# A change to a kernel

A Trainium2 kernel in Tile for eight cores. Each change is traced through the code before it is run; then its result is given, and at the end why.

## The inputs

From the reference program:

~~~python
kernel_name = 'mk_vit_tower_d1_tok_img768_r4_a7be16'
~~~

The reference program's inputs, by name, type and shape, before any split over the cores:

~~~text
x: bfloat16 [64, 3, 224, 224]
L0_tok_ln1_g: bfloat16 [768]
L0_tok_ln1_b: bfloat16 [768]
L0_tok_W: bfloat16 [768, 192]
L0_tok_b: bfloat16 [192]
L0_tok_ln2_g: bfloat16 [192]
L0_tok_ln2_b: bfloat16 [192]
L0_attn_w_qkv: bfloat16 [576, 192]
L0_attn_b_qkv: bfloat16 [576]
L0_attn_w_proj: bfloat16 [192, 192]
L0_attn_b_proj: bfloat16 [192]
L0_ffn_ln1_g: bfloat16 [192]
L0_ffn_ln1_b: bfloat16 [192]
L0_ffn_in_w: bfloat16 [576, 192]
L0_ffn_in_b: bfloat16 [576]
L0_ffn_out_w: bfloat16 [192, 192]
L0_ffn_out_b: bfloat16 [192]
L0_ffn_mlp_w1: bfloat16 [192, 768]
L0_ffn_mlp_b1: bfloat16 [768]
L0_ffn_mlp_w2: bfloat16 [768, 192]
L0_ffn_mlp_b2: bfloat16 [192]
L0_ffn_ln2_g: bfloat16 [192]
L0_ffn_ln2_b: bfloat16 [192]
L0_ffn_gate_w: bfloat16 [4, 192]
L0_ffn_gate_b: bfloat16 [4]
L0_ffn_exp_w1: bfloat16 [4, 192, 768]
L0_ffn_exp_b1: bfloat16 [4, 768]
L0_ffn_exp_w2: bfloat16 [4, 768, 192]
L0_ffn_exp_b2: bfloat16 [4, 192]
~~~

## The kernel

This version passes the check below.

~~~python
from itertools import chain
from concourse import mybir
from concourse.masks import make_identity
F32 = mybir.dt.float32
BF = mybir.dt.bfloat16
ALU = mybir.AluOpType
ACTF = mybir.ActivationFunctionType
NG = 2
NT = 7
P = 112
D = 192
GC = NT * P
EPS = 1e-5
LO, HI = 1e-30, 1e30
CHUNKS = ((0, 4), (4, 3))
def input_shard_spec():
    return {"x": (("core_a", "core_b", "hbm"), None, None, None)}
class Kern:
    def __init__(self, tc, ins, outs):
        self.tc, self.nc, self.ins, self.out = tc, tc.nc, ins, outs[0]
    def tile(self, shape, dt, name):
        return self.const.tile(shape, dt, name=name)
    def padded(self, shape, name, ones=False, eng=None):
        t = self.tile(shape, BF, name)
        flat = t[96:128].rearrange("p a b c -> p (a b c)" if len(shape) == 4 else "p a b -> p (a b)" if len(shape) == 3 else "p a b c d -> p (a b c d)")
        (eng or self.nc.vector).memset(flat.bitcast(F32), 0.0)
        if ones:
            flat = t[96:97, 1].rearrange("p a b -> p (a b)") if len(shape) == 4 else t[96:97, 1]
            (eng or self.nc.vector).memset(flat.bitcast(mybir.dt.uint32), 0x3F803F80)
        return t
    def mm(self, shape, dt, name):
        return self.pmm.tile(shape, dt, name=name, tag="mm")
    def load_x(self, g, X):
        for b in range(4):
            for wh in range(2):
                for c in range(3):
                    src = self.ins["x"][4 * g + b, c, :, wh * P:wh * P + P].rearrange("(h q) w -> h q w", q=16)
                    lo = 56 * wh + 14 * b
                    turn = (self.nc.sync, self.nc.gpsimd, self.nc.sync, self.nc.gpsimd, self.nc.sync, self.nc.scalar)
                    eng = (self.nc.gpsimd if c == 1 else self.nc.sync) if g else self.nc.gpsimd if b and 3 * wh + c == 4 else turn[3 * wh + c]
                    eng.dma_start(out=X[lo:lo + 14, g, c], in_=src)
    def row_bcast(self, name, n=P):
        t = self.tile([n, D], BF, name=f"bc_{name}")
        self.nc.gpsimd.dma_start(out=t[:], in_=self.ins[name][None, :].to_broadcast([n, D]))
        return t
    def setup_a(self):
        nc, ins = self.nc, self.ins
        self.wtg = self.hp.tile([128, 2, 6, D], BF, name="wtg", tag="hT")
        wt = self.wtg[:, 0]
        nc.scalar.dma_start(out=wt.rearrange("r (ph c) e -> r ph c e", ph=2),
                            in_=ins["L0_tok_W"][:, :].rearrange("(ph r c) e -> r ph c e", ph=2, c=3))
        self.g1 = self.tile([128, 6], BF, "g1")
        self.b1 = self.tile([128, 6], BF, "b1")
        for t, n in ((self.g1, "L0_tok_ln1_g"), (self.b1, "L0_tok_ln1_b")):
            nc.scalar.dma_start(out=t[:].rearrange("r (ph c) -> r ph c", ph=2),
                                in_=ins[n][:].rearrange("(ph r c) -> r ph c", ph=2, c=3))
        self.ident = self.tile([128, 128], BF, "ident")
        make_identity(nc, self.ident[:])
        self.ones = self.tile([128, 128], BF, "ones")
        nc.vector.memset(self.ones[:], 1.0)
        self.mhalf = self.tile([P, NT], F32, "mhalf")
        nc.vector.memset(self.mhalf[:], -0.5)
        self.eps = self.tile([P, 1], F32, "eps")
        nc.vector.memset(self.eps[:], EPS)
        junk = self.tile([P, 1], F32, "junk")
        nc.scalar.activation(out=junk[:], in_=self.eps[:], func=ACTF.Sqrt)
    def setup(self):
        nc, ins = self.nc, self.ins
        wt, wg, g1, b1 = self.wtg[:, 0], self.wtg[:, 1], self.g1, self.b1
        nc.vector.tensor_tensor(out=wg, in0=wt, in1=g1[:].unsqueeze(2).to_broadcast([128, 6, D]), op=ALU.mult)
        b1bc = self.work.tile([128, 6, P], BF, name="b1bc", tag="xk")
        nc.vector.tensor_copy(out=b1bc[:], in_=b1[:].unsqueeze(2).to_broadcast([128, 6, P]))
        ps = self.mm([128, 2, D], F32, "ps_c")
        for i in range(6):
            nc.tensor.matmul(ps[:, 0, :], lhsT=self.ones[:], rhs=wg[:, i, :], start=i == 0, stop=i == 5)
        for i in range(6):
            nc.tensor.matmul(ps[:P, 1, :], lhsT=b1bc[:, i, :], rhs=wt[:, i, :], start=i == 0, stop=i == 5)
        cs = self.tmp.tile([128, D], F32, name="cs")
        nc.scalar.mul(cs[:], ps[:, 0, :], 1.0 / 768)
        self.wc = self.tile([128, 6, D + 1], BF, "wc")
        nc.vector.tensor_tensor(out=self.wc[:, :, 0:D], in0=wg, in1=cs[:].unsqueeze(1).to_broadcast([128, 6, D]), op=ALU.subtract)
        nc.vector.memset(self.wc[:, :, D:D + 1], 1.0)
        self.cbc = self.tile([P, D], F32, "cbc")
        nc.vector.tensor_copy(out=self.cbc[:], in_=ps[:P, 1, :])
        hot = self.mm([128, 512], F32, "hot")
        rhs = self.wtg[:].rearrange("p a b c -> p (a b c)")
        for i in range(14):
            nc.tensor.matmul(hot[:], lhsT=self.ones[:], rhs=rhs[:, 0:512], start=True, stop=True)
        self.turn = 0
        self.wqk = [self.padded([128, 2, 2, 12, 16], f"wqk{l}") for l in range(2)]
        self.wv = [self.padded([128, 2, 12, 16], f"wv{l}") for l in range(2)]
        self.wpt = [self.padded([128, 2, D], f"wpt{l}") for l in range(2)]
        self.xTs = [self.padded([128, 2, GC], f"xT{i}", True, None if i < 2 else nc.gpsimd) for i in range(3)]
        self.ks = [self.padded([128, 2, GC], f"k{i}", eng=nc.gpsimd if i == 0 else None) for i in range(2)]
        for i, t in enumerate(self.ks):
            (nc.vector if i else nc.gpsimd).memset(t[96:97].rearrange("p a b -> p (a b)").bitcast(mybir.dt.uint32), 0x3F803F80)
        self.recs = self.tile([128, 2 * NG * 4, 2, 12], F32, "recs")
        self.qm = [self.xp.tile([128, 2, 6, GC], BF, name="qm0", tag="X")]
        self.zt = self.tile([128, 294], BF, "zt")
        nc.gpsimd.memset(self.zt[:96].bitcast(F32), 0.0)
        nc.gpsimd.memset(self.zt[96:128].bitcast(mybir.dt.uint32), 0xC300C300)
    def pads(self):
        nc = self.nc
        self.aTs = [self.padded([128, 2, NT * 2, 56], f"aT{i}", True, nc.gpsimd) for i in range(2)]
        self.gw = self.padded([128, 2, 4], "gw", eng=nc.gpsimd)
        self.w1 = self.padded([128, 2, 5, 768], "w1", eng=nc.gpsimd)
        self.tri = self.tile([P, NT, 4, 4], F32, "tri")
        nc.gpsimd.memset(self.tri[:], 0.0)
        for e in range(1, 4):
            self.last = nc.gpsimd.memset(self.tri[:, :, e, 0:e], 1.0).ins
    def clear_queries(self, qm):
        for m in range(2):
            self.nc.sync.dma_start(out=qm[:, m].rearrange("p b c -> p (b c)").rearrange("p (r f) -> p r f", f=294),
                                   in_=self.zt[:].unsqueeze(1).to_broadcast([128, 16, 294]))
    def load_attn(self, l):
        nc, ins = self.nc, self.ins
        wq, wp = (("L0_attn_w_qkv", "L0_attn_w_proj"), ("L0_ffn_in_w", "L0_ffn_out_w"))[l - 1]
        stage = self.pp.tile([97, 2112], BF, name=f"stage{l}", tag="pt")
        nat = stage[:96, 0:1152].rearrange("r (a k) -> r a k", a=6)
        natp = stage[:96, 1152:1536].rearrange("r (a k) -> r a k", a=2)
        bt = stage[96:97, 1536:2112]
        nc.sync.dma_start(out=nat, in_=ins[wq][:, :].rearrange("(a r) k -> r a k", r=96))
        nc.sync.dma_start(out=natp, in_=ins[wp][:, :].rearrange("(a r) k -> r a k", r=96))
        return nat, natp, bt
    def load_bias(self, l, loaded):
        nc, ins = self.nc, self.ins
        bq, bp = (("L0_attn_b_qkv", "L0_attn_b_proj"), ("L0_ffn_in_b", "L0_ffn_out_b"))[l - 1]
        eng = nc.gpsimd if l == 1 else nc.sync
        eng.dma_start(out=loaded[2], in_=ins[bq][None, :])
        eng.dma_start(out=self.wpt[l - 1][96:97, 1, :], in_=ins[bp][None, :])
    def setup_attn(self, l, loaded):
        nc = self.nc
        nat, natp, bt = loaded
        copy, small = (nc.scalar.copy, nc.gpsimd) if l == 1 else (nc.vector.tensor_copy, nc.vector)
        wqk, wv, wpt = self.wqk[l - 1], self.wv[l - 1], self.wpt[l - 1]
        order = "k (d h) -> k h d" if l == 1 else "k (h d) -> k h d"
        for kk in range(2):
            ps = self.mm([96, 576], BF, "ps_w")
            for a in range(6):
                nc.tensor.transpose(ps[:, a * 96:(a + 1) * 96], nat[:, a, kk * 96:(kk + 1) * 96], self.ident[:96, :96])
            for s in range(3):
                src = ps[:, s * D:(s + 1) * D].rearrange(order, h=12)
                dst = wv[:96, kk] if s == 2 else wqk[:96, kk, s]
                copy(out=dst, in_=src)
            yield
        for s in range(3):
            src = bt[:, s * D:(s + 1) * D].rearrange(order, h=12)
            dst = wv[96:97, 1] if s == 2 else wqk[96:97, 1, s]
            small.tensor_copy(out=dst, in_=src)
        ps = self.mm([96, 2, D], BF, "ps_wp")
        for kk in range(2):
            for o in range(2):
                nc.tensor.transpose(ps[:, kk, o * 96:(o + 1) * 96], natp[:, o, kk * 96:(kk + 1) * 96], self.ident[:96, :96])
        copy(out=wpt[:96], in_=ps[:])
        yield
    def load_ffn(self):
        nc, ins = self.nc, self.ins
        w1 = self.w1
        w2 = self.tile([128, 5, 6, D], BF, "w2")
        for kk in range(2):
            nc.sync.dma_start(out=w1[:96, kk, 4, :], in_=ins["L0_ffn_mlp_w1"][kk * 96:(kk + 1) * 96, :])
            nc.sync.dma_start(out=w1[:96, kk, 0:4, :], in_=ins["L0_ffn_exp_w1"][:, kk * 96:(kk + 1) * 96, :].rearrange("e k h -> k e h"))
        nc.sync.dma_start(out=w1[96:97, 1, 4, :], in_=ins["L0_ffn_mlp_b1"][None, :])
        nc.sync.dma_start(out=w1[96:97, 1, 0:4, :], in_=ins["L0_ffn_exp_b1"][:, :][None, :, :])
        nc.sync.dma_start(out=w2[:, 4], in_=ins["L0_ffn_mlp_w2"][:, :].rearrange("(m r) e -> r m e", r=128))
        for e in range(4):
            nc.sync.dma_start(out=w2[:, e], in_=ins["L0_ffn_exp_w2"][e].rearrange("(m r) e -> r m e", r=128))
        self.w2 = w2
        self.gn = self.tile([4, D], BF, "gn")
        nc.sync.dma_start(out=self.gn[:], in_=ins["L0_ffn_gate_w"][:, :])
        nc.sync.dma_start(out=self.gw[96:97, 1, :], in_=ins["L0_ffn_gate_b"][None, :])
        self.eb2 = self.tile([4, D], BF, "eb2")
        nc.sync.dma_start(out=self.eb2[:], in_=ins["L0_ffn_exp_b2"][:, :])
        self.mb2 = self.row_bcast("L0_ffn_mlp_b2")
        self.aff = {}
        for k in (1, 2):
            g = self.tile([96, 2, 2], BF, f"aff{k}")
            nc.sync.dma_start(out=g[:, 0, :], in_=ins[f"L0_ffn_ln{k}_g"][:].rearrange("(a r) -> r a", r=96))
            nc.sync.dma_start(out=g[:, 1, :], in_=ins[f"L0_ffn_ln{k}_b"][:].rearrange("(a r) -> r a", r=96))
            self.aff[k] = g
    def setup_ffn(self):
        nc = self.nc
        ps = self.mm([96, 2, 4], BF, "ps_g")
        for kk in range(2):
            nc.tensor.transpose(ps[:, kk, :], self.gn[:, kk * 96:(kk + 1) * 96], self.ident[:4, :4])
        nc.vector.tensor_copy(out=self.gw[:96], in_=ps[:])
        for k, g in tuple(self.aff.items()):
            self.aff[k] = self.tile([96, 2, 2], F32, f"afff{k}")
            nc.vector.tensor_copy(out=self.aff[k][:], in_=g[:])
    def rsqrt(self, out, var, eps, act=False):
        nc = self.nc
        if act:
            nc.scalar.activation(out=out, in_=var, func=ACTF.Sqrt, bias=self.eps[:])
            nc.vector.reciprocal(out=out, in_=out)
            return
        nc.vector.tensor_scalar(out=out, in0=var, scalar1=eps, scalar2=None, op0=ALU.add)
        nc.gpsimd.tensor_tensor(out=out, in0=out, in1=self.mhalf[:, 0:out.shape[-1]], op=ALU.pow)
    def stats(self, src, t0, n, want_var=False, act=False):
        nc = self.nc
        st = self.work.tile([P, 4, 6], F32, name="st", tag="st")
        mv = self.work.tile([P, 4, 2], F32, name="mv", tag="mv", bufs=4)
        for i in range(n):
            nc.vector.bn_stats(out=st[:, i, :], in_=src[:, t0 + i, :])
            nc.vector.bn_aggr(out=mv[:, i, :], in_=st[:, i, :])
        rs = self.work.tile([P, 4], F32, name="rstd", tag="rstd", bufs=4)
        self.rsqrt(rs[:, 0:n], mv[:, 0:n, 1], EPS, act)
        return (mv[:, :, 0], rs) if not want_var else (mv[:, :, 0], rs, mv[:, :, 1])
    def apply(self, dst, d0, src, t0, n, mean, rstd, act=False):
        nc = self.nc
        if act:
            off = self.work.tile([P, 4], F32, name="off", tag="off")
            nc.vector.scalar_tensor_tensor(out=off[:, 0:n], in0=mean[:, 0:n], scalar=-1.0, in1=rstd[:, 0:n], op0=ALU.mult, op1=ALU.mult)
        for i in range(n):
            if act and i % 2:
                nc.scalar.activation(out=dst[:, d0 + i, :], in_=src[:, t0 + i, :], func=ACTF.Identity, scale=rstd[:, i:i + 1], bias=off[:, i:i + 1])
            else:
                nc.vector.tensor_scalar(out=dst[:, d0 + i, :], in0=src[:, t0 + i, :], scalar1=mean[:, i:i + 1],
                                        scalar2=rstd[:, i:i + 1], op0=ALU.subtract, op1=ALU.mult)
    def new_xT(self):
        self.turn += 1
        return self.xTs[self.turn % 3]
    def flip(self, xT, src, s0, t0, n, aff=None, img=False, wide=False):
        nc = self.nc
        for kk in range(2):
            ps = self.psS.tile([96, 4 * P], BF, name="psT", tag="S") if wide else self.mm([96, 4 * P], BF, "psT")
            for i in range(n):
                nc.tensor.transpose(ps[:, i * P:(i + 1) * P], src[:, s0 + i, kk * 96:(kk + 1) * 96], self.ident[:P, :P])
            dst, sp = xT[:96, kk, t0 * P:(t0 + n) * P], ps[:, 0:n * P]
            if img:
                dst = xT[:96, kk, :].rearrange("k (b u h) -> k u b h", b=4, h=14)[:, 2 * t0:2 * (t0 + n)]
                sp = sp.rearrange("k (u b h) -> k u b h", b=4, h=14)
            if aff is None:
                nc.vector.tensor_copy(out=dst, in_=sp)
            else:
                nc.vector.tensor_scalar(out=dst, in0=sp, scalar1=aff[:, 0, kk:kk + 1], scalar2=aff[:, 1, kk:kk + 1],
                                        op0=ALU.mult, op1=ALU.add)
    def pixels(self, g, X, t, s_):
        nc = self.nc
        a = g == 0
        if t == 0:
            s_["ssq"] = self.tile([P, NT], F32, f"ssq{g}")
            s_["y"] = self.big.tile([P, NT, D + 1], F32, name=f"yr{g}", tag="b1")
            s_["Y"] = []
        xs = self.work.tile([P, 768], BF, name="xs", tag="xs", bufs=3)
        (nc.vector if a else nc.gpsimd).tensor_copy(out=xs[:].rearrange("p (a w) -> p a w", w=16),
                                                    in_=X[:, g, :, :, t * 16:(t + 1) * 16].rearrange("p c q w -> p (c q) w"))
        yield
        sq = self.work.tile([P, 768], BF, name="sq", tag="sq", bufs=1)
        nc.scalar.activation(out=sq[:], in_=xs[:], func=ACTF.Square, accum_out=s_["ssq"][:, t:t + 1])
        ps = self.ppo.tile([128, 6, P], BF, name="psX", tag="po")
        for ph in range(2):
            for c in range(3):
                nc.tensor.transpose(ps[:, ph * 3 + c, :], xs[:, c * 256 + ph * 128:c * 256 + (ph + 1) * 128], self.ident[:P, :P])
        yield
        xk = self.work.tile([128, 6, P], BF, name="xk", tag="xk")
        copy = nc.vector.tensor_copy if a or t > 2 else nc.scalar.copy
        copy(out=xk[:], in_=ps[:])
        if a:
            if t in (0, 4):
                s_["Y"].append(self.psS.tile([128, 2, 512], F32, name="Y", tag="S"))
            py = self.quarters(s_["Y"][-1])[:, t % 4, 0:D + 1]
        else:
            py = self.mm([P, D + 1], F32, "py")[:]
        for i in range(6):
            nc.tensor.matmul(py, lhsT=xk[:, i, :], rhs=self.wc[:, i, :], start=i == 0, stop=i == 5)
        yield
        if not a:
            copy(out=s_["y"][:, t, :], in_=py)
        yield
    def pipeline(self, units):
        for i in range(len(units) + 2):
            for d, n in ((0, 1), (1, 1), (2, 1)):
                if 0 <= i - d < len(units):
                    next(units[i - d], None)
            yield
    def quarters(self, Y):
        return Y[:P].rearrange("p a (b f) -> p (a b) f", b=2)
    def variance1(self, s_, yp, t0, n):
        nc = self.nc
        m = self.work.tile([P, NT], F32, name="m", tag="m")
        rs = self.work.tile([P, NT], F32, name="rs", tag="rs")
        nc.vector.tensor_scalar(out=m[:, 0:n], in0=yp[:, 0:n, D], scalar1=1.0 / 768, scalar2=None, op0=ALU.mult)
        nc.vector.tensor_tensor(out=m[:, 0:n], in0=m[:, 0:n], in1=m[:, 0:n], op=ALU.mult)
        nc.vector.scalar_tensor_tensor(out=rs[:, 0:n], in0=s_["ssq"][:, t0:t0 + n], scalar=1.0 / 768, in1=m[:, 0:n], op0=ALU.mult, op1=ALU.subtract)
        return rs
    def scaled(self, s_, yp, rs, t0, n):
        for t in range(t0, t0 + n):
            self.nc.vector.scalar_tensor_tensor(out=s_["y"][:, t, 0:D], in0=yp[:, t - t0, 0:D], scalar=rs[:, t - t0:t - t0 + 1],
                                                in1=self.cbc[:], op0=ALU.mult, op1=ALU.add)
    def gains(self, eng, z, h0, t0, n):
        bc = lambda v: v[:].unsqueeze(1).to_broadcast([P, n, D])
        eng.tensor_tensor(out=z[:, 0:n, :], in0=z[:, 0:n, :], in1=bc(self.g2), op=ALU.mult)
        eng.tensor_tensor(out=h0[:, t0:t0 + n, :], in0=z[:, 0:n, :], in1=bc(self.b2), op=ALU.add)
    def chain_b(self, s_, t0, n, xn, xT):
        h0, y = s_["h0"], s_["y"][:, :, 0:D]
        yp = s_["y"][:, t0:t0 + n]
        rs = self.variance1(s_, yp, t0, n)
        self.rsqrt(rs[:, 0:n], rs[:, 0:n], EPS)
        yield
        self.scaled(s_, yp, rs, t0, n)
        z = self.work.tile([P, 4, D], BF, name="z", tag="z")
        mean, r2 = self.stats(y, t0, n)
        yield
        self.apply(z, 0, y, t0, n, mean, r2)
        self.gains(self.nc.vector, z, h0, t0, n)
        mean, r3 = self.stats(h0, t0, n)
        yield
        self.apply(xn, t0, h0, t0, n, mean, r3)
        yield
        self.flip(xT, xn, t0, t0, n, img=True)
        yield
    def moments(self, src, t0, n):
        nc = self.nc
        st = self.work.tile([P, 4, 6], F32, name="st", tag="st")
        mv = self.work.tile([P, 4, 2], F32, name="mv", tag="mv", bufs=4)
        for i in range(n + 1):
            if i < n:
                nc.vector.bn_stats(out=st[:, i, :], in_=src[:, t0 + i, :])
            if i:
                nc.vector.bn_aggr(out=mv[:, i - 1, :], in_=st[:, i - 1, :])
        rs = self.work.tile([P, 4], F32, name="rstd", tag="rstd", bufs=4)
        nc.scalar.activation(out=rs[:, 0:n], in_=mv[:, 0:n, 1], func=ACTF.Sqrt, bias=self.eps[:])
        return mv, rs
    def chain_a(self, s_, t0, n, xn, xT):
        nc = self.nc
        h0, y = s_["h0"], s_["y"][:, :, 0:D]
        yp = self.quarters(s_["Y"][t0 // 4])
        rs = self.variance1(s_, yp, t0, n)
        nc.scalar.activation(out=rs[:, 0:n], in_=rs[:, 0:n], func=ACTF.Sqrt, bias=self.eps[:])
        yield
        nc.vector.reciprocal(out=rs[:, 0:n], in_=rs[:, 0:n])
        self.scaled(s_, yp, rs, t0, n)
        mv, r2 = self.moments(y, t0, n)
        yield
        nc.vector.reciprocal(out=r2[:, 0:n], in_=r2[:, 0:n])
        z = self.work.tile([P, 4, D], BF, name="z", tag="z")
        self.apply(z, 0, y, t0, n, mv[:, :, 0], r2, True)
        yield
        self.gains(nc.vector, z, h0, t0, n)
        mv, r3 = self.moments(h0, t0, n)
        yield
        nc.vector.reciprocal(out=r3[:, 0:n], in_=r3[:, 0:n])
        self.apply(xn, t0, h0, t0, n, mv[:, :, 0], r3, True)
        s_["rs"] = r3
        yield
        self.flip(xT, xn, t0, t0, n, img=True, wide=True)
        yield
    def qkv(self, l, g, xT, W, s_):
        nc = self.nc
        wqk, wv, wpt = W
        q = self.qkp.tile([96, 2, GC], BF, name=f"q{l}{g}", tag="q")
        k = self.ks[g]
        qm = self.qm[g]
        early = l == 1 and g == 0
        both = l == 1
        v = s_["v"] = self.qkp.tile([P, 4, 2, 12, 17], BF, name=f"v{l}{g}", tag="v")
        nc.gpsimd.memset(v[:, :, :, :, 16:17], 1.0)
        s_.update(k=k, qm=qm, wpt=wpt)
        def bank(odd, shape, name):
            return self.psS.tile(shape, F32, name=name, tag="S") if early and odd else self.mm(shape, F32, name)
        def evac(odd):
            return nc.scalar.copy if both and odd else nc.vector.tensor_copy
        for m in range(2):
            for s in range(2):
                if m and s:
                    early = both = False
                both = both and (early or m == 0)
                for ip in range(2):
                    ps = bank(ip, [96, 392], "psqk")
                    cols = slice(ip * 392, ip * 392 + 392)
                    for kk in range(2):
                        nc.tensor.matmul(ps[:], lhsT=wqk[:, kk, s].rearrange("k h d -> k (h d)")[:, m * 96:(m + 1) * 96],
                                         rhs=xT[:, kk, cols], start=kk == 0, stop=kk == 1)
                    evac(ip)(out=(k if s else q)[:96, m, cols], in_=ps[:])
                    if s or not ip:
                        yield
                if s == 0:
                    for i in range(6):
                        (nc.gpsimd if (i % 2 if early else i > 3) and m == 0 else nc.sync).dma_start(out=qm[16 * i:16 * i + 16, m, i, :], in_=q[16 * i:16 * i + 16, m])
                    yield "half" if m else None
            for b in range(2 * m, 2 * m + 2):
                ps = bank(b % 2, [P, 2, D], "psv")
                for ch in range(2):
                    for kk in range(2):
                        lhs = xT[:, kk, b * 196 + 84 * ch:b * 196 + 84 * ch + P]
                        nc.tensor.matmul(ps[:, ch, :], lhsT=lhs, rhs=wv[:, kk].rearrange("k h d -> k (h d)"), start=kk == 0, stop=kk == 1)
                self.mark = evac(b % 2)(out=v[:, b, :, :, 0:16], in_=ps[:].rearrange("p c (h d) -> p c h d", d=16)).ins
                yield
    def row_max(self, k, qm, b):
        nc = self.nc
        nm = self.work.tile([128, 2, 12], F32, name="nm", tag="nm", bufs=1)
        for m in range(2):
            for qc in range(2):
                for i3 in range(2):
                    S = self.psS.tile([128, 2, 512], F32, name="Sm", tag="S")
                    for j in range(3):
                        i = 3 * i3 + j
                        nc.tensor.matmul(S[:, j // 2, (j % 2) * 196:(j % 2) * 196 + 196], lhsT=qm[:96, m, i, b * 196 + 68 * qc:b * 196 + 68 * qc + 128],
                                         rhs=k[:96, m, b * 196:(b + 1) * 196], start=True, stop=True, skip_group_check=True)
                    for j in range(3):
                        nc.vector.reduce_max(out=nm[:, qc, 6 * m + 3 * i3 + j:6 * m + 3 * i3 + j + 1],
                                             in_=S[:, j // 2, (j % 2) * 196:(j % 2) * 196 + 196], axis=mybir.AxisListType.X)
        nb = self.work.tile([128, 2, 12], BF, name="nb", tag="nb", bufs=1)
        nc.vector.tensor_scalar(out=nb[:], in0=nm[:], scalar1=-1.0, scalar2=None, op0=ALU.mult)
        nt = self.work.tile([12, 196], BF, name="nt", tag="nt", bufs=1)
        for qc in range(2):
            ps = self.mm([12, 128], BF, "pnm")
            nc.tensor.transpose(ps[:], nb[:, qc, :], self.ident[:])
            nc.vector.tensor_copy(out=nt[:, 68 * qc:68 * qc + 128], in_=ps[:])
        for m in range(2):
            nc.sync.dma_start(out=qm[96:97, m, :, b * 196:(b + 1) * 196], in_=nt[6 * m:6 * m + 6, :])
    def core(self, l, g, s_, safe=False):
        nc = self.nc
        k, qm, v = s_["k"], s_["qm"], s_["v"]
        aT = self.aTs[g]
        pos, ats = {}, {}
        def scores(b, m, pr):
            S = self.psS.tile([128, 2, 512], F32, name="S", tag="S")
            for ch in range(2):
                nc.tensor.matmul(S[:P, ch, 0:392], lhsT=k[:, m, b * 196 + 84 * ch:b * 196 + 84 * ch + P],
                                 rhs=qm[:, m, 2 * pr:2 * pr + 2, b * 196:(b + 1) * 196], start=True, stop=True)
            pt = self.pp.tile([P, 2, 392], BF, name="pt", tag="pt")
            nc.scalar.activation(out=pt[:], in_=S[:P, :, 0:392], func=ACTF.Exp, scale=0.25)
            return pt
        def values(b, m, pr, pt):
            if m == 0 and pr == 0:
                pos[b] = self.ppo.tile([128, 2, 12, 17], F32, name="po", tag="po")
            for i in range(2):
                h = 6 * m + 2 * pr + i
                for qc in range(2):
                    for ch in range(2):
                        kn = 84 if ch == 0 else P
                        c0 = i * 196 + 68 * qc
                        nc.tensor.matmul(pos[b][:, qc, h, :], lhsT=pt[:kn, ch, c0:c0 + 128], rhs=v[:kn, b, ch, h, :],
                                         start=ch == 0, stop=ch == 1, skip_group_check=True)
        def normed(b):
            rec = self.recs[:, (2 * l - 2 + g) * 4 + b].unsqueeze(3)
            nc.vector.reciprocal(out=rec, in_=pos[b][:, :, :, 16:17])
            ats[b] = self.work.tile([128, 2, 12, 16], BF, name="at", tag="at")
            nc.vector.tensor_tensor(out=ats[b][:], in0=pos[b][:, :, :, 0:16], in1=rec.to_broadcast([128, 2, 12, 16]), op=ALU.mult)
        def turned(b):
            pt = self.mm([96, 2, 2, 128], BF, "pat")
            for kk in range(2):
                for qc in range(2):
                    nc.tensor.transpose(pt[:, kk, qc, :], ats[b][:, qc].rearrange("p h d -> p (h d)")[:, kk * 96:(kk + 1) * 96], self.ident[:])
            for qc, (u0, u1, c0) in enumerate(((0, 9, 0), (9, 14, 58))):
                nc.vector.tensor_copy(out=aT[:96, :, u0:u1, b * 14:(b + 1) * 14],
                                      in_=pt[:, :, qc, c0:c0 + 14 * (u1 - u0)].rearrange("k a (u h) -> k a u h", h=14))
        pairs = [(b, m, pr) for b, m in ((0, 0), (1, 0), (0, 1), (1, 1), (2, 0), (2, 1), (3, 0), (3, 1)) for pr in range(3)]
        pts, done = {}, []
        for i in range(27):
            if i < 24:
                b, m, pr = pairs[i]
                if safe and m == 0 and pr == 0:
                    self.row_max(k, qm, b)
                pts[i] = scores(*pairs[i])
            if done:
                turned(done.pop())
            if 1 < i < 26:
                b, m, pr = pairs[i - 2]
                values(b, m, pr, pts.pop(i - 2))
                if m == 1 and pr == 2:
                    normed(b)
                    done.append(b)
            yield
    def safe_sums(self):
        nc = self.nc
        flat = self.recs[:].rearrange("p a q h -> p (a q h)")
        ok = self.work.tile([128, 8 * NG * 24], BF, name="ok", tag="xs", bufs=3)
        okp = self.work.tile([128, 1], BF, name="okp", tag="okp", bufs=1)
        nc.vector.tensor_scalar(out=ok[:], in0=flat, scalar1=LO, scalar2=None, op0=ALU.is_gt)
        nc.vector.scalar_tensor_tensor(out=ok[:], in0=flat, scalar=HI, in1=ok[:], op0=ALU.is_lt, op1=ALU.mult)
        nc.vector.tensor_reduce(out=okp[:], in_=ok[:], axis=mybir.AxisListType.X, op=ALU.min)
        ok = self.work.tile([128, 8], BF, name="oks", tag="oks", bufs=1)
        nc.vector.tensor_copy(out=ok[:], in_=okp[:].to_broadcast([128, 8]))
        every = self.work.tile([128, 8, 8], BF, name="every_ok", tag="eok", bufs=1)
        with self.tc.collective(replica_groups=[list(range(8))], shared_outs=[every[:]], sems=1) as cc:
            (recv,) = cc.sems
            cc.remote_dma_broadcast_einops(every[:], ok[:], remote_sem=recv, repeat="R p f -> S p R f")
            cc.wait_inc(recv, 16, acquire=[every[:]])
        return every
    def count(self, every):
        nc = self.nc
        both = self.work.tile([128, 1], F32, name="both", tag="both", bufs=1)
        nc.vector.reduce_sum(out=both[:], in_=every[:, :, 0], axis=mybir.AxisListType.X)
        sums = self.work.tile([128, 1], BF, name="sums", tag="sums", bufs=1)
        nc.vector.tensor_copy(out=sums[:], in_=both[:])
        ps = self.mm([1, 1], F32, "psf")
        nc.tensor.matmul(ps[:], lhsT=sums[:], rhs=self.ones[:, 0:1], start=True, stop=True)
        n = self.work.tile([1, 1], mybir.dt.int32, name="fine", tag="fine", bufs=1)
        nc.vector.tensor_copy(out=n[:], in_=ps[:])
        return n
    def add_proj(self, g, s_, res, out):
        nc = self.nc
        aT, wpt = self.aTs[g], s_["wpt"]
        for t0 in range(0, NT, 2):
            n = min(2, NT - t0)
            ps = self.mm([P, 2, D], F32, "psp")
            for i in range(n):
                t = t0 + i
                for kk in range(2):
                    nc.tensor.matmul(ps[:, i, :], lhsT=aT[:, kk, 2 * t:2 * t + 2, :].rearrange("k u p -> k (u p)"), rhs=wpt[:, kk, :], start=kk == 0, stop=kk == 1)
            nc.vector.tensor_tensor(out=out[:, t0:t0 + n, :], in0=ps[:, 0:n, :], in1=res[:, t0:t0 + n, :], op=ALU.add)
            yield
    def expert(self, e, xT, t0, n, hT=None):
        nc = self.nc
        if hT is None:
            hT = self.hp.tile([128, 6, 4 * P], BF, name="hT", tag="hT")
        N = n * P
        for mp in range(3):
            S = self.psS.tile([128, 2, 512], F32, name="S", tag="S")
            for i in range(2):
                m = 2 * mp + i
                for kk in range(2):
                    nc.tensor.matmul(S[:, i, 0:N], lhsT=self.w1[:, kk, e, m * 128:(m + 1) * 128],
                                     rhs=xT[:, kk, t0 * P:t0 * P + N], start=kk == 0, stop=kk == 1)
            nc.scalar.activation(out=hT[:, 2 * mp:2 * mp + 2, 0:N], in_=S[:, :, 0:N], func=ACTF.Gelu)
        return hT
    def w2mm(self, e, hT, ps, i):
        for m in range(6):
            self.nc.tensor.matmul(ps, lhsT=hT[:, m, i * P:(i + 1) * P], rhs=self.w2[:, e, m, :], start=m == 0, stop=m == 5)
    def ffn_in(self, g, s_):
        nc = self.nc
        x1 = s_["x1"]
        if "xT" not in s_:
            s_["xT"], s_["x1b"] = self.xTs[2 - g], self.big.tile([P, NT, D], F32, name=f"x1b{g}", tag="b1")
        xT, x1b = s_["xT"], s_["x1b"]
        for t0, n in CHUNKS:
            self.flip(xT, x1, t0, t0, n)
            yield
        nc.gpsimd.tensor_tensor(out=x1b[:], in0=x1[:], in1=self.mb2[:].unsqueeze(1).to_broadcast([P, NT, D]), op=ALU.add)
        yield
    def mlp(self, g, s_):
        nc = self.nc
        xT, x2, h1 = s_["xT"], s_["x1b"], s_["h1"]
        xTe = s_["xTe"] = self.xTs[2 * g]
        xm = self.work.tile([P, NT, D], BF, name=f"xm{g}", tag="xn")
        hs, ms = [], []
        s_["hs"] = hs
        for t0, n in CHUNKS:
            hs.append(self.expert(4, xT, t0, n))
            yield
        for hT, (t0, n) in zip(hs, CHUNKS):
            for i in range(n):
                ps = self.mm([P, D], F32, "psm")
                self.w2mm(4, hT, ps[:], i)
                nc.vector.tensor_tensor(out=x2[:, t0 + i, :], in0=ps[:], in1=x2[:, t0 + i, :], op=ALU.add)
            ms.append(self.stats(x2, t0, n))
            yield
        for (mean, rs), (t0, n) in zip(ms, CHUNKS):
            self.apply(xm, t0, x2, t0, n, mean, rs)
            self.flip(xTe, xm, t0, t0, n, self.aff[2])
            yield
        nc.gpsimd.tensor_tensor(out=x2[:], in0=x2[:], in1=h1[:], op=ALU.add)
    def gate(self, g, s_):
        nc = self.nc
        xT, base, h1 = s_["xTe"], s_["x1b"], s_["h1"]
        pg = self.mm([P, NT, 4], F32, "pg")
        for t in range(NT):
            for kk in range(2):
                nc.tensor.matmul(pg[:, t, :], lhsT=xT[:, kk, t * P:(t + 1) * P], rhs=self.gw[:, kk, :], start=kk == 0, stop=kk == 1)
        W = lambda n, s: self.work.tile(s, F32, name=f"{n}{g}", tag=n)
        yield
        lg = W("lg", [P, NT, 4])
        nc.vector.tensor_copy(out=lg[:], in_=pg[:])
        sh = [P, NT, 4, 4]
        le, lo = lg[:].unsqueeze(3).to_broadcast(sh), lg[:].unsqueeze(2).to_broadcast(sh)
        c1, c2 = W("c1", sh), W("c2", sh)
        nc.vector.tensor_tensor(out=c1[:], in0=lo, in1=le, op=ALU.is_gt)
        nc.vector.tensor_tensor(out=c2[:], in0=lo, in1=le, op=ALU.is_equal)
        nc.vector.tensor_tensor(out=c2[:], in0=c2[:], in1=self.tri[:], op=ALU.mult)
        nc.vector.tensor_tensor(out=c1[:], in0=c1[:], in1=c2[:], op=ALU.add)
        sel, tmp, ss = W("sel", [P, NT, 4]), W("tmp", [P, NT, 4]), W("ss", [P, NT, 1])
        nc.vector.reduce_sum(out=sel[:].unsqueeze(3), in_=c1[:], axis=mybir.AxisListType.X)
        nc.vector.tensor_scalar(out=sel[:], in0=sel[:], scalar1=1.5, scalar2=None, op0=ALU.is_lt)
        nc.vector.tensor_tensor(out=tmp[:], in0=sel[:], in1=lg[:], op=ALU.mult)
        nc.vector.reduce_sum(out=ss[:], in_=tmp[:], axis=mybir.AxisListType.X)
        nc.vector.scalar_tensor_tensor(out=tmp[:], in0=ss[:].to_broadcast([P, NT, 4]), scalar=-0.5, in1=lg[:], op0=ALU.mult, op1=ALU.add)
        yield
        nc.scalar.activation(out=tmp[:], in_=tmp[:], func=ACTF.Tanh)
        nc.vector.tensor_scalar(out=tmp[:], in0=tmp[:], scalar1=0.5, scalar2=0.5, op0=ALU.mult, op1=ALU.add)
        gt = W("gt", [P, NT, 4])
        nc.vector.tensor_tensor(out=gt[:], in0=tmp[:], in1=sel[:], op=ALU.mult)
        gb = self.work.tile([P, NT, 4], BF, name=f"gb{g}", tag="gb")
        nc.vector.tensor_copy(out=gb[:], in_=gt[:])
        pgt = self.mm([4, GC], BF, "pgt")
        for t in range(NT):
            nc.tensor.transpose(pgt[:, t * P:(t + 1) * P], gb[:, t, :], self.ident[:P, :P])
        yield
        gT = self.work.tile([4, GC], BF, name=f"gT{g}", tag="gT")
        nc.vector.tensor_copy(out=gT[:], in_=pgt[:])
        for t0 in range(0, NT, 2):
            n = min(2, NT - t0)
            ps = self.mm([P, 2, D], F32, "psb")
            for i in range(n):
                nc.tensor.matmul(ps[:, i, :], lhsT=gT[:, (t0 + i) * P:(t0 + i + 1) * P], rhs=self.eb2[:], start=True, stop=True)
            nc.vector.tensor_tensor(out=base[:, t0:t0 + n, :], in0=ps[:, 0:n, :], in1=base[:, t0:t0 + n, :], op=ALU.add)
        s_["gt"] = gt
    def experts(self, g, s_, piecewise=False):
        nc = self.nc
        xT, base, res = s_["xTe"], s_["x1b"], s_["x"]
        def second(e, hT, t0, n, only=None):
            gt = s_["gt"]
            for i in range(n) if only is None else (only,):
                ps = self.mm([P, D], F32, "pse")
                self.w2mm(e, hT, ps[:], i)
                t = t0 + i
                nc.vector.scalar_tensor_tensor(out=(res if e == 3 else base)[:, t, :], in0=ps[:], scalar=gt[:, t, e:e + 1],
                                               in1=base[:, t, :], op0=ALU.mult, op1=ALU.add)
        last = None
        for t0, n in CHUNKS:
            for e in range(4):
                hT = self.expert(e, xT, t0, n)
                if piecewise and t0 and e == 3:
                    for i in range(n):
                        second(*last, i)
                        second(e, hT, t0, n, i)
                        yield
                    return
                if last:
                    second(*last)
                last = (e, hT, t0, n)
                yield
        second(*last)
    def share(self, g, res, t0=0, n=NT, last=False, pieces=None):
        nc, tc = self.nc, self.tc
        if t0 == 0:
            self.every = self.xp.tile([P, 8 * NT * D], BF, name=f"every{g}", tag="X")
        every = self.every[:, 8 * t0 * D:8 * (t0 + n) * D].rearrange("p (r f) -> p r f", r=8)
        with tc.collective(replica_groups=[list(range(8))], shared_outs=[every], sems=1) as cc:
            (recv,) = cc.sems
            if pieces is None:
                cc.remote_dma_broadcast_einops(every, res[:, t0:t0 + n].rearrange("p t e -> p (t e)"), remote_sem=recv, repeat="R p f -> S p R f")
            for t in pieces or ():
                i = t - t0
                cc.remote_dma_broadcast_einops(every[:, :, i * D:(i + 1) * D], res[:, t], remote_sem=recv, repeat="R p f -> S p R f")
            cc.wait_inc(recv, 16 * len(pieces or (0,)), acquire=[every])
        step = 4
        for r in range(0, 8, step):
            for wh in range(2):
                out = self.out[:].rearrange("(r g b) (h w t) e -> w g (b h) r (t e)", g=NG, b=4, w=2, t=NT)[wh, g]
                out = out[:, r:r + step, t0 * D:(t0 + n) * D]
                eng = nc.scalar if last and wh else nc.sync
                eng.dma_start(out=out, in_=every[56 * wh:56 * wh + 56, r:r + step])
    def run(self):
        nc, tc = self.nc, self.tc
        with (tc.sbuf_pool(name="const", bufs=1) as self.const, tc.sbuf_pool(name="xp", bufs=2) as self.xp,
              tc.sbuf_pool(name="work", bufs=2) as self.work, tc.sbuf_pool(name="tmp", bufs=1) as self.tmp, tc.sbuf_pool(name="big", bufs=2) as self.big, tc.sbuf_pool(name="xt", bufs=2) as self.xt,
              tc.sbuf_pool(name="qkp", bufs=2) as self.qkp, tc.sbuf_pool(name="pp", bufs=4) as self.pp,
              tc.sbuf_pool(name="hp", bufs=3) as self.hp,
              tc.psum_pool(name="psS", bufs=2) as self.psS, tc.psum_pool(name="pmm", bufs=2) as self.pmm,
              tc.psum_pool(name="ppo", bufs=2) as self.ppo):
            X = self.xp.tile([P, NG, 3, 16, P], BF, name="X", tag="X")
            self.setup_a()
            self.load_x(0, X)
            self.setup()
            self.tb = self.row_bcast("L0_tok_b")
            self.g2 = self.row_bcast("L0_tok_ln2_g")
            self.b2 = self.row_bcast("L0_tok_ln2_b")
            nc.vector.tensor_tensor(out=self.cbc[:], in0=self.cbc[:], in1=self.tb[:], op=ALU.add)
            loaded = self.load_attn(1)
            self.load_x(1, X)
            self.load_bias(1, loaded)
            self.clear_queries(self.qm[0])
            st = [dict(h0=self.tile([P, NT, D], BF, f"h0_{g}"), h1=self.tile([P, NT, D], BF, f"h1_{g}")) for g in range(NG)]
            A, B = st
            def first(g):
                xn = self.work.tile([P, NT, D], BF, name=f"xa{g}", tag="xn")
                xT = self.new_xT()
                c = [self.chain_b(st[g], *CHUNKS[i], xn, xT) for i in range(2)]
                for k, i in enumerate((0, 0, 1, 0, 1, 0, 1, 0, 1, 1)):
                    next(c[i])
                    yield
                    if k == 5:
                        qm = self.xp.tile([128, 2, 6, GC], BF, name="qm1", tag="X")
                        self.clear_queries(qm)
                        self.qm.append(qm)
                yield from self.qkv(1, g, xT, W1, st[g])
            def second(g):
                yield from self.add_proj(g, st[g], st[g]["h0"], st[g]["h1"])
                yield from self.prep2(g, st[g], W2)
            def third(g):
                yield from self.add_proj(g, st[g], st[g]["x"], st[g]["x1"])
                yield from self.ffn_in(g, st[g])
            def go(gen, n=1):
                for _ in range(n):
                    next(gen, None)
            W1, W2 = ((self.wqk[l], self.wv[l], self.wpt[l]) for l in range(2))
            def late():
                with tc.issue_after(self.last):
                    loaded = self.load_attn(2)
                    self.load_bias(2, loaded)
                    self.load_ffn()
                yield
                with tc.issue_after(self.mark):
                    self.weave(self.setup_attn(2, loaded), None)
                    self.setup_ffn()
                yield
            f1 = first(1)
            with tc.manual_schedule(engines={mybir.EngineType.PE, mybir.EngineType.Activation, mybir.EngineType.DVE, mybir.EngineType.Pool}):
                pa = [self.pixels(0, X, t, A) for t in range(NT)]
                pb = [self.pixels(1, X, t, B) for t in range(NT)]
                xn = self.work.tile([P, NT, D], BF, name="xa0", tag="xn")
                xT = self.new_xT()
                go(pa[0])
                go(pa[1])
                go(pa[0])
                c = []
                for t in range(1, NT):
                    if t + 1 < NT:
                        go(pa[t + 1])
                    go(pa[t])
                    go(pa[t - 1], 2)
                    if t == 5:
                        c.append(self.chain_a(A, *CHUNKS[0], xn, xT))
                        go(c[0])
                go(pa[6], 2)
                c.append(self.chain_a(A, *CHUNKS[1], xn, xT))
                go(c[0])
                go(c[1])
                for p in pb[:2]:
                    go(p)
                self.weave(self.setup_attn(1, loaded), None)
                for p in pb[2:]:
                    go(p)
                self.pads()
                units = self.pipeline(pb)
                q0 = self.qkv(1, 0, xT, W1, A)
                for k in "0u1u0u1u01u0u11qqqqufqquqqfuf":
                    go(dict(zip("01uqf", (*c, units, q0, f1)))[k])
                junk = self.tile([P, 1], F32, "junk2")
                nc.scalar.activation(out=junk[:], in_=A["rs"][:, 0:1], func=ACTF.Exp)
                go(f1)
            if True:
                a1 = self.core(1, 0, A)
                self.weave(self.head(a1, 10), chain(q0, self.head(f1, 6)), 1.0)
                self.weave(a1, chain(self.to_half(f1), late()), 1.3)
            s0, s1 = second(0), second(1)
            if True:
                self.weave(self.core(1, 1, B), chain(f1, self.to_half(s0)), 1.2)
            if True:
                self.weave(self.core(2, 0, A), chain(s0, self.to_half(s1)), 1.2)
            if True:
                self.weave(self.core(2, 1, B), chain(s1, third(0)), 0.9)
            def ffn():
                mA, mB, gA, gB, eA = self.mlp(0, A), self.mlp(1, B), self.gate(0, A), self.gate(1, B), self.experts(0, A)
                go(mA, 2)
                self.weave(third(1), None)
                go(mA, 2)
                go(mB)
                go(mA)
                go(mB)
                go(mA, 2)
                go(gA)
                go(mB)
                go(gA)
                go(mB)
                go(eA)
                go(gA, 2)
                go(mB)
                go(eA)
                go(mB, 2)
                go(gB)
                go(eA)
                go(gB)
                go(eA)
                go(gB)
                go(eA)
                go(gB)
                self.weave(eA, None)
                self.share(0, A["x"])
                eB = self.experts(1, B, True)
                go(eB, 5)
                yield
                self.share(1, B["x"], *CHUNKS[0])
                go(eB, 2)
                self.weave(eB, None)
                self.share(1, B["x"], *CHUNKS[1], last=True, pieces=range(4, NT))
            every_ok = self.safe_sums()
            fast = ffn()
            go(fast)
            n = self.count(every_ok)
            fine = nc.values_load(n[0:1, 0:1], min_val=0, max_val=1024, skip_runtime_bounds_check_because="a count of at most 128 partitions of 8 cores")
            go(fast)
            with tc.If(fine < 1024, preferred_fallthrough_block=False):
                for g in range(NG):
                    self.qm[g] = self.xp.tile([128, 2, 6, GC], BF, name=f"qms{g}", tag="X")
                    self.clear_queries(self.qm[g])
                for l, prep in ((1, lambda g: self.prep1(g, st[g], W1)), (2, second)):
                    for g in range(NG):
                        self.weave(prep(g), None)
                        self.weave(self.core(l, g, st[g], True), None)
                self.weave(third(0), None)
                self.weave(ffn(), None)
    def to_half(self, gen):
        for step in gen:
            yield
            if step == "half":
                return
    def head(self, gen, n):
        for _ in range(n):
            next(gen)
            yield
    def weave(self, main, side, ratio=0.0):
        due = 0.0
        for _ in main:
            due += ratio
            while side is not None and due >= 1.0:
                due -= 1.0
                next(side, None)
        for _ in side or ():
            pass
    def prep1(self, g, s_, W):
        h0 = s_["h0"]
        xn = self.work.tile([P, NT, D], BF, name=f"xa{g}", tag="xn")
        xT = self.new_xT()
        for t0, n in CHUNKS:
            mean, rs = self.stats(h0, t0, n)
            yield
            self.apply(xn, t0, h0, t0, n, mean, rs)
            self.flip(xT, xn, t0, t0, n, img=True)
            yield
        yield from self.qkv(1, g, xT, W, s_)
    def prep2(self, g, s_, W):
        nc = self.nc
        h1 = s_["h1"]
        if "x" not in s_:
            s_["x"] = self.work.tile([P, NT, D], BF, name=f"x{g}", tag="x")
            s_["x1"] = self.work.tile([P, NT, D], BF, name=f"x1{g}", tag="x1")
        x = s_["x"]
        xn = self.work.tile([P, NT, D], BF, name=f"xb{g}", tag="xn")
        xT = self.new_xT()
        mv = s_["mv"] = self.work.tile([P, NT, 2], F32, name=f"mv2{g}", tag="mv2")
        def ready(t0, n):
            st = self.work.tile([P, 4, 6], F32, name="st", tag="st")
            for i in range(n):
                nc.vector.bn_stats(out=st[:, i, :], in_=h1[:, t0 + i, :])
                nc.vector.bn_aggr(out=mv[:, t0 + i, :], in_=st[:, i, :])
            r2 = self.work.tile([P, 4], F32, name=f"r2{g}", tag="r2")
            nc.vector.tensor_scalar(out=r2[:, 0:n], in0=mv[:, t0:t0 + n, 1], scalar1=1.0 + EPS, scalar2=EPS * EPS, op0=ALU.mult, op1=ALU.add)
            nc.gpsimd.tensor_tensor(out=r2[:, 0:n], in0=r2[:, 0:n], in1=self.mhalf[:, 0:n], op=ALU.pow)
            return r2
        r2 = []
        for c in CHUNKS:
            r2.append(ready(*c))
            yield
        for r, (t0, n) in zip(r2, CHUNKS):
            self.apply(xn, t0, h1, t0, n, mv[:, t0:t0 + n, 0], r)
            yield
        for t0, n in CHUNKS:
            self.flip(xT, xn, t0, t0, n, self.aff[1], img=True)
            yield
        yield from self.qkv(2, g, xT, W, s_)
        rs = self.work.tile([P, NT], F32, name=f"rx{g}", tag="rx")
        self.rsqrt(rs[:], mv[:, :, 1], EPS)
        for t in range(NT):
            nc.gpsimd.tensor_scalar(out=x[:, t, :], in0=h1[:, t, :], scalar1=mv[:, t, 0:1], scalar2=rs[:, t:t + 1], op0=ALU.subtract, op1=ALU.mult)
        yield
def kernel(tc, ins, outs):
    Kern(tc, ins, outs).run()
~~~

## The check

Each version is built for the chip and then run in the instruction-level simulator with its race detector on. The run must end, and the outputs must be finite and agree with the reference within bounds. A version can fail by a data race, a semaphore race, a deadlock, NaN or inf, wrong values, a read of memory that it has not written, or a refusal by the build. The simulator fills memory that was never written with NaN and refuses most reads of bytes that still belong to an earlier tile. Tile gives a tile its slot at its first write; tiles of one tag take their slots in the order in which the code first writes them, while other ready work may be reordered; a deadlock over slots is found when the kernel is built. The race detector takes semaphore waits and drains, with what follows from them, as order. Queue order serves between TensorE's matmuls and transposes, except in the row-tile case below; on another engine it does not order a compute instruction's write after an earlier compute instruction's read, whatever the distance. It also counts as data races, when nothing orders them, two engines on one PSUM bank and 32-partition quadrant, reads included; two matmuls from different row tiles of one tiling mode into one bank and quadrant; and two Pool instructions in which different Q7 cores both read or both write the same 16 partitions, the cores being counted from each operand's start partition. A wait on an engine's compute instruction covers its earlier compute instructions. Most reads of SBUF or PSUM bytes last written under another tensor's name are refused, padding included.

## Change 1, to the kernel above

~~~diff
--- before.py
+++ after.py
@@ -726,7 +726,7 @@
                 self.pads()
                 units = self.pipeline(pb)
                 q0 = self.qkv(1, 0, xT, W1, A)
-                for k in "0u1u0u1u01u0u11qqqqufqquqqfuf":
+                for k in "0u1u010u10u11uqqqqufqquqqfuuf":
                     go(dict(zip("01uqf", (*c, units, q0, f1)))[k])
                 junk = self.tile([P, 1], F32, "junk2")
                 nc.scalar.activation(out=junk[:], in_=A["rs"][:, 0:1], func=ACTF.Exp)
~~~

### Trace

1. The diff has one hunk: the string driving `go(dict(zip("01uqf", ...)))` changes from `0u1u0u1u01u0u11qqqqufqquqqfuf` to `0u1u010u10u11uqqqqufqquqqfuuf`. It alters the emission order of `chain_a` steps (0, 1), `pipeline(pb)` steps (u), `qkv` steps (q) and `first(1)` steps (f). Tags touched by order include `S`, `mm`, `po`, `xs`, `xk`, `b1`, `st`, `mv`, `rstd`, `off`, `z`. No shape or index changes.

2. Counts. Old: four 0, five 1, nine u, eight q, three f. New head `0u1u010u10u11u`: four 0, five 1, five u. New tail `qqqqufqquqqfuuf`: eight q, four u, three f. Totals are equal. `pipeline` yields len+2 = 9 times, so all nine u calls are still made. With u removed, the 0/1 order is 0,1,0,1,0,1,0,1,1 in both, and the q/f order is also the same. Only u calls move, all to later places or the same place.

3. Does `f` read `y` before it is written? Call u_i (from 0) runs step 2 of unit i, step 3 of unit i-1, and step 4 of unit i-2, which is `copy(out=s_["y"][:, t, :], in_=py)`. The first f runs `variance1` on `s_["y"][:, 0:4]` and `ssq[:, 0:4]`. Row 3 is copied in u5. The new string has five u before `qqqq` and one after, so u0..u5 precede the first f: exactly enough. `ssq` column 3 comes from u3. Closed, with no call to spare.

4. The second f is `chain_b` chunk 0 step 2: `scaled` and `stats` on rows 0..3, emitted after u6. It rewrites rows 0..3; u7 and u8 copy rows 5 and 6, which are disjoint. The third f, by `(0, 0, 1, ...)`, is chunk 1 step 1 and reads rows 4..6. Row 6 is copied in u8, the ninth u; the new `fuuf` puts u7 and u8 before it. The later `go(f1)` is chunk 0 step 3. Closed.

5. Does `qkv` read `xT` before the flips? Chunk 0 entered the loop with two of six steps done and chunk 1 with one; four 0 and five 1 finish both, the final flip being the last `1` in `11`. The first q follows. Closed by `flip(..., wide=True)` preceding it.

6. `mm` has two slots. `py` of unit i-1 lives from u_i to u_{i+1}. During `qqqq`, unit 3's `py` (from u4) is held, where the old order held unit 4's. With `early`, `bank` takes `mm` only for even items, and each is evacuated in its own step, so one free slot suffices. In u5 the new `py` of unit 4 takes the other slot before unit 3 is copied out, leaving one held. The same holds for u6 after `fqq`, then `qqf`, u7, u8; after u8 none is held. No tile waits on a release emitted later, if a free slot is taken as available; the old order already required that, since its `qqqq` used two `mm` tiles beside a held `py`. Closed.

7. `S` has two slots. `Y[0]` is last read by chunk 0 step 2, `Y[1]` by chunk 1 step 2 (the first `1`). The first wide flip is the fourth `0`, after it. The odd `bank` tiles follow all flips. Closed. `po`: each u writes `psX` i, then evacuates i-1; at most two are live.

8. `xs` has three slots and Pool makes all seven copies before `pads`. Copy 6 waits for unit 3's transposes and Square in u3, which now comes after chunk 0's flip. Does anything before u3 wait on Pool work behind copy 6? `chain_a` uses Act for the square root and `gains(nc.vector, ...)`; its flips use PE and DVE. No Pool operand appears there, and `wqk` evacuation is Act work. The small bias copies on Pool stand in `setup_attn`, emitted after copies 0 and 1 only. The `v` memset and `pow` are emitted after u3. No cycle. Pool's own order is unchanged since u adds no Pool instruction.

9. Work tags: `st`, `mv`, `rstd`, `off` and `z` are allocated only by 0, 1 and f, whose order is unchanged. `A["rs"]` is chunk 1's tile; the two `rstd` tiles that f adds reuse slots of older ones, with four slots. `xk` and `sq` rotate within u alone. `yr1` takes the second `b1` slot at u2. Closed.

10. New neighbours on DVE, Act and PE are only reordered independent work. Conflicts in one PSUM tile remain ordered by Tile's tracked dependencies, and separate live PSUM tiles have separate banks; the Trainium skill's bank × quadrant rule is therefore kept. No arithmetic changes.

11. Weighing: the riskiest access is the first f's read of `y` rows 0..3, closed by u5 emitted just before it. No fault was found; the remaining risk is slot behaviour under the manual schedule. The forecast is a pass.

Verdict before the run: it passes the check (chance of passing: 93 in 100).

### Result

The version passed the check.

## Why change 1 passed

A near version read memory that it had not written, or went out of bounds:

~~~text
concourse.bass_interp.WorkerFailure: Worker process crashed during simulation: 1 (exit code 1), 2 (exit code 1), 3 (exit code 1), 4 (exit code 1), 5 (exit code 1), 6 (exit code 1), 7 (exit code 1), 8 (exit code 1)
Worker 1 raised RuntimeError: Attempt to read data for sbuf tensor yr1_456 (id: 73) accessed memory that's partially uninitialized
(The other workers' errors are in this exception's `raised`, and on stderr.)
~~~

From that version to this one:

~~~diff
--- before.py
+++ after.py
@@ -727,5 +727,5 @@
                 units = self.pipeline(pb)
                 q0 = self.qkv(1, 0, xT, W1, A)
-                for k in "0u1u010u10u11uqqqqufqquqqfuf":
+                for k in "0u1u010u10u11uqqqqufqquqqfuuf":
                     go(dict(zip("01uqf", (*c, units, q0, f1)))[k])
                 junk = self.tile([P, 1], F32, "junk2")
~~~

The riskiest read is the third `f`, the first step of `chain_b` for chunk `(4, 3)`. `variance1` there reads column `D` of `yr1` rows 4 to 6.

Row t is written by `copy(out=s_["y"][:, t, :], in_=py)`, the fourth step of unit t. `pipeline` runs it in call t + 2, counting calls from 0, so row 6 needs the ninth `u`. The string ending `fuuf` makes five `u` calls before `qqqq`, then one, one and two, nine in all, and the last two precede the third `f`.

The near version ends `fuf` and makes eight calls. Row 5 is copied, row 6 never, so the read of rows 4 to 6 meets memory never written. Its message says `yr1_456` is "partially uninitialized", which fits. It names no instruction; likely it is the `tensor_scalar` in `variance1` that reads `yp[:, 0:n, D]`.

The deciding rule is the check's: most reads of memory that the kernel has not written are refused, as the near version's was. The call count comes from the code. The first `f` has no slack either: row 3 arrives in call 5, the sixth `u`, just before it.

On a chip. No chip run of this version is shown, and a pass in the simulator leaves that open.

The trace in hindsight. Step 4 decided it: "Row 6 is copied in u8, the ninth u; the new `fuuf` puts u7 and u8 before it", exactly the lines in which the near version differs. Step 3's count for rows 0 to 3 also recounts correctly, as do the totals in step 2. Step 11 names the first `f` as the riskiest access, while the near version broke at row 6, which only the third `f` reads; step 4 had closed that one too. Step 6 assumed that a free slot counts as available; the pass settles that, and the Pool ordering of step 8, for this build and simulator run only.

To carry over. When hand-interleaved generator calls are moved, count the producer calls before each consumer, including the pipeline's lag (here row t needs call t + 2), and check that the last row is reached as well as the first.
